# A change to a kernel

A Trainium2 kernel in raw Bass. Each change is traced through the code before it is run; then its result is given, and at the end why.

## The inputs

From the reference program:

~~~python
kernel_name = 'mk_gps_d2_gnn_r16_a26f34'
~~~

The reference program's inputs, by name, type and shape:

~~~text
x: float32 [3125, 256]
src: int32 [100000]
dst: int32 [100000]
edge_weight: float32 [100000]
L0_gnn_W_self: float32 [256, 256]
L0_gnn_W_neighbor: float32 [256, 256]
L0_gnn_bias: float32 [256]
L0_mix_W_qkv: float32 [256, 768]
L0_mix_b_qkv: float32 [768]
L0_mix_W_out: float32 [256, 256]
L0_mix_b_out: float32 [256]
L0_ffn_W1: float32 [256, 1024]
L0_ffn_b1: float32 [1024]
L0_ffn_Wg: float32 [1024, 8]
L0_ffn_bg: float32 [8]
L0_ffn_Wd: float32 [8, 1024, 256]
L0_ffn_bd: float32 [8, 256]
L1_gnn_weight: float32 [256, 256]
L1_gnn_bias: float32 [256]
L1_mix_Wq: float32 [256, 256]
L1_mix_bq: float32 [256]
L1_mix_Wk: float32 [256, 256]
L1_mix_bk: float32 [256]
L1_mix_Wv: float32 [256, 256]
L1_mix_bv: float32 [256]
L1_mix_Wo: float32 [256, 256]
L1_mix_bo: float32 [256]
L1_mix_W1: float32 [256, 1024]
L1_mix_b1: float32 [1024]
L1_mix_W2: float32 [1024, 256]
L1_mix_b2: float32 [256]
L1_mix_ln1_g: float32 [256]
L1_mix_ln1_b: float32 [256]
L1_mix_ln2_g: float32 [256]
L1_mix_ln2_b: float32 [256]
L1_ffn_Wg: float32 [256, 8]
L1_ffn_bg: float32 [8]
L1_ffn_W1: float32 [8, 256, 512]
L1_ffn_b1: float32 [8, 512]
L1_ffn_W2: float32 [8, 512, 256]
L1_ffn_b2: float32 [8, 256]
~~~

## The kernel

This version passes the check below. Parts that the changes do not touch are left out, as marked.

~~~python
import math
from contextlib import ExitStack
import concourse.bass as bass
from concourse import mybir
F32 = mybir.dt.float32
BF16 = mybir.dt.bfloat16
I32 = mybir.dt.int32
ALU = mybir.AluOpType
ACT = mybir.ActivationFunctionType
AX = mybir.AxisListType
N, E, D = 3125, 100000, 256
B = 125
NB = N // B
KC = D // 128
NT = E // B
TR, TC = 100, NT // 100
GS, GR = 8, 4
CH = GS * GR
NTP = NT + CH + 1
MAXT = NT - CH + 1
# ... lines 21 to 27 left out
G = 5
NS = NB // G
HALVES = ((0, 3 * B), (3 * B, G * B))
PT = 2 * B
MAXP = -(-N // PT)
CAP = N + PT
# ... lines 34 to 43 stand in the diff
    eng.sem_clear(sem)
class Chain:
    def __init__(self, eng, sem):
        self.eng, self.sem, self.n = eng, sem, 0
# ... lines 48 to 51 left out
    def restart(self):
        if self.n:
            self.eng.sem_clear(self.sem)
        self.n = 0
def program(nc, a, out):
    ctx = ExitStack()
    with ctx:
        def sb(name, shape, dt=F32):
            return ctx.enter_context(nc.sbuf_tensor(name, shape, dt))
        def sem(name):
            return ctx.enter_context(nc.semaphore(name))
        def pair(name):
            return [sem(name + "0"), sem(name + "1")]
# ... lines 65 to 68 left out
        feat1 = nc.dram_tensor("feat1", (N, D), F32).ap()
        rows_a = nc.dram_tensor("rows_a", (N, 2 * D), F32).ap()
        rows_b = nc.dram_tensor("rows_b", (N, 3 * D), F32).ap()
        agg_rows0 = nc.dram_tensor("agg_rows0", (N, D), F32).ap()
        agg_rows1 = nc.dram_tensor("agg_rows1", (N, D + 1), F32).ap()
        rows_x = nc.dram_tensor("rows_x", (N, D), F32).ap()
        sorted_in = nc.dram_tensor("sorted_in", (E0 * CAP, D), F32).ap()
        sorted_out = nc.dram_tensor("sorted_out", (ALLP * PT, D), F32).ap()
# ... lines 77 to 97 left out
        cum_tab = sb("cum_tab", [1, NB + 1], I32)
# ... lines 99 to 106 left out
        xg = sb("xg", [B, CH + 1, D + 1])
        oh = sb("oh", [B, CH + 1, B])
        inv_out = sb("inv_out", [B, NB])
# ... lines 110 to 112 left out
        pos_tab = sb("pos_tab", [B, 2, NB], I32)
        pos_cur = sb("pos_cur", [B, 2, G], I32)
        pos_get = [sb(f"pos_get{j}", [B, 2, G], I32) for j in range(2)]
        p_tab = sb("p_tab", [B, NB])
        p_cur = sb("p_cur", [B, G])
# ... lines 118 to 140 left out
        be = sb("be", [B, 2, D])
# ... lines 142 to 150 left out
        def cut(at, n, parts=B):
            return arena[0:parts, at:at + n]
        row_a = cut(0, 2560).rearrange("p (i n) -> p i n", i=G)
        row_b = cut(2560, 3840).rearrange("p (i n) -> p i n", i=G)
# ... lines 155 to 173 stand in the diff
        sd = sb("sd", [B, G])
        rs = sb("rs", [B, G])
# ... lines 176 to 180 left out
        def scratch(rows, at, n):
            return xg[0:rows, at:at + n, :].rearrange("p a b -> p (a b)")
        e_i32 = [scratch(TR, 4 * i, 4)[:, 0:TC * B].bitcast(I32) for i in range(2)]
        e_f32 = [scratch(TR, 8 + 4 * i, 4)[:, 0:TC * B] for i in range(3)]
# ... lines 185 to 191 stand in the diff
        range_t = scratch(NB, 0, 16)
        t_min, t_max, t_msk, t_val, t_iot = (range_t[:, NT * i:NT * i + NT] for i in range(5))
# ... lines 194 to 204 left out
        deg_full, deg_free, deg_ps_full = pair("degree_onehot_full"), pair("degree_onehot_free"), sem("degree_counted")
# ... lines 206 to 221 left out
        v_full = sem("vector_stage_full")
        ht_full = pair("hidden_full")
        act_in2, act_out2 = pair("phi_act_in"), pair("phi_act_out")
# ... lines 225 to 227 left out
        aggt_free, aggs_ready, aggs_in = sem("agg_rows_stored"), sem("step_aggs_stored"), sem("step_aggs_loaded")
        w_full, w_free = pair("expert_w_full"), pair("expert_w_free")
# ... lines 230 to 237 stand in the diff
        pos_full, scattered = sem("positions_made"), sem("rows_scattered")
        got, got_used, sum_in = pair("results_gathered"), pair("results_used"), pair("sum_rows_loaded")
        sum_full, sum_free = pair("sum_full"), pair("sum_stored")
        routes_full, tails_stored, sorted_done, out_filled = (
# ... lines 242 to 248 stand in the diff
            return ap[ds(s * (G * B), G * B), :].rearrange("(i p) d -> p i d", p=B)
        def wview(w):
            return w.rearrange("(c p) n -> p c n", p=128)
        def row(v, p=B):
            return v.partition_broadcast(p)
        def pair_rows(ap, e, t):
            if isinstance(t, int):
                return ap[t * PT + e * CAP:t * PT + e * CAP + PT, :].rearrange("(i p) d -> p i d", p=B)
            return ap[ds(t * PT + e * CAP, PT), :].rearrange("(i p) d -> p i d", p=B)
        def loads(layer, e):
            return 16 * (2, 3)[layer] * (e // 2 + 1) + 16 * 2 * (E0 // 2) * layer
        def flat(ap):
            return ap.rearrange("p a d -> p (a d)")
        ctx.enter_context(nc.allow_non_contiguous_dma(reason="bias columns and block tables, a few KB"))
# ... lines 263 to 269 stand in the diff
                sp.wait_ge(routes_full, layer + 1)
                for e in range(E0):
                    tail = sp.value_load(tail_tab[0:1, e:e + 1], min_val=CAP * e, max_val=CAP * e + N)
                    sp.dma_start(sorted_in[ds(tail, PT), :].rearrange("(i p) d -> p i d", p=B),
                                 zeros[:, :].unsqueeze(1).to_broadcast([B, PT // B, D])).then_inc(tails_stored, 16)
                sp.wait_ge(tails_stored, 16 * E0 * (layer + 1))
                sp.wait_ge((rowx_free, fout_free)[layer], 16)
                sp.wait_ge(scattered, 16 * (NB * (1, 3)[layer] + 1))
                for e in range(E0):
                    n = sp.value_load(pair_tab[0:1, e:e + 1], min_val=1, max_val=MAXP)
# ... lines 280 to 288 left out
            for i in range(5):
                sp.dma_start(x_big[:, 5 * i:5 * i + 5, :], xv[:, 5 * i:5 * i + 5, :]).then_inc(l_x, 16)
# ... lines 291 to 305 left out
            for i in range(NS):
                sp.wait_ge(feat0_full, i + 1)
                sp.dma_start(fv[:, G * i:G * i + G, :], x_big[:, G * i:G * i + G, :]).then_inc(feat0_stored, 16)
# ... lines 309 to 323 left out
            with sp.Fori(0, NS) as s:
                take(sp, xa_used)
                sp.dma_start(x1, rows(a["x"], s)).then_inc(xa_in, 16)
                sp.dma_start(y, rows(feat0, s)).then_inc(xa_in, 16)
                take(sp, rowa_full)
                sp.dma_start(rows(rows_a, s), row_a).then_inc(rowa_free, 16)
# ... lines 330 to 332 left out
            ov = sorted_out.rearrange("(g i p) d -> g p i d", p=B, i=6)
            for g in range(ALLP // 3):
                sp.dma_start(ov[g], zeros[:, :].unsqueeze(1).to_broadcast([B, 6, D])).then_inc(out_filled, 16)
            with sp.Fori(0, NS) as s:
                take(sp, rowa_used)
                sp.dma_start(row_a, rows(rows_a, s)).then_inc(rowa_in, 16)
                take(sp, aggs_ready)
                sp.dma_start(agg_s[:, :, 0:D], rows(agg_rows0, s)).then_inc(rowa_in, 16)
# ... lines 341 to 360 stand in the diff
            sp.dma_start(b1_col[:, :], a["L1_mix_b1"].rearrange("(j p) -> p j", p=128)).then_inc(l_c, 16)
# ... lines 362 to 395 stand in the diff
                    take(sp, sum_full[j])
                    sp.dma_start(rows(out, s - 2), sums[j][3]).then_inc(sum_free[j], 16)
                sp.dma_start(sums[j][0], rows(rows_x, s)).then_inc(sum_in[j], 16)
            take(sp, rowx_used)
            for j in range(2):
                sum_step(j, j)
            with sp.Fori(1, NS // 2) as p:
# ... lines 403 to 405 left out
            for j, s in ((1, NS - 2), (0, NS - 1)):
                take(sp, sum_full[j])
                sp.dma_start(rows(out, s), sums[j][3]).then_inc(sum_free[j], 16)
# ... lines 409 to 411 left out
        def _(pool):
# ... lines 413 to 440 left out
            def indices(g):
                lo = pool.value_load(lo_tab[0:1, g % NB:g % NB + 1], min_val=0, max_val=NT - 1)
                pool.tensor_copy(idx_cur[g % 2][:, :], src_i[:, ds(lo, CH)]).then_inc(idx_full, 1)
            def gather(layer, b, feat):
# ... lines 445 to 448 left out
                for k in range(GR):
# ... lines 450 to 452 left out
                    for s in range(GS * k, GS * k + GS):
                        pool.indirect_dma_start(
                            xg[:, s, 0:D], None, feat,
                            bass.IndirectOffsetOnAxis(ap=idx_cur[g % 2][:, s:s + 1], axis=0)).then_inc(xg_full[k], 16)
                with pool.Fori(0, n) as c:
                    at = nc.s_assert_within(pool.snap(lo + c + CH), 0, NTP - 1,
                                            skip_runtime_bounds_check_because="a block's last tile lies inside the table")
                    take(pool, tail_free)
                    pool.tensor_copy(idx_tail[:, :], src_i[:, ds(at, 1)]).then_inc(tail_idx, 1)
                    take(pool, tail_idx)
                    pool.indirect_dma_start(
                        xg[:, CH, 0:D], None, feat,
                        bass.IndirectOffsetOnAxis(ap=idx_tail[:, 0:1], axis=0)).then_inc(tail_full, 16)
            def expert_w(layer, e):
                if layer or e >= 2:
                    take(pool, w_free[e % 2])
                full = w_full[e % 2]
                if layer == 0:
                    pool.dma_start(wd_sb[e % 2], a["L0_ffn_Wd"][e].rearrange("(j p) d -> p j d", p=128)).then_inc(full, 16)
                    pool.dma_start(be[:, e % 2, :], row(a["L0_ffn_bd"][e])).then_inc(full, 16)
                else:
                    pool.dma_start(w1e_sb[e % 2], wview(a["L1_ffn_W1"][e])).then_inc(full, 16)
                    pool.dma_start(w2e_sb[e % 2], a["L1_ffn_W2"][e].rearrange("(j p) d -> p j d", p=128)).then_inc(full, 16)
                    pool.dma_start(be[:, e % 2, :], row(a["L1_ffn_b2"][e])).then_inc(full, 16)
# ... lines 477 to 483 left out
            def collect(s, j, dsts):
                take(pool, got_used[j])
                n = len(dsts)
                chain(pool.tensor_copy(pos_get[j][:, 0:n, :], pos_tab[:, 0:n, ds(s * G, G)]))
                chain.restart()
                for k, dst in enumerate(dsts):
                    for i in range(G):
                        pool.indirect_dma_start(
                            dst[:, i, :], None, sorted_out,
                            bass.IndirectOffsetOnAxis(ap=pos_get[j][:, k, i:i + 1], axis=0)).then_inc(got[j], 16)
            indices(0)
            for b in range(AA * NS):
                gather(0, b, feat0)
            for e in range(2):
                expert_w(0, e)
            for b in range(AA * NS, NB):
                gather(0, b, feat0)
                if b >= AA * NS + AB and (b - AA * NS) % AB == 0:
# ... lines 502 to 526 stand in the diff
                expert_w(1, e)
            take(pool, sorted_done)
            with pool.Fori(0, NS // 2) as p:
                for j in range(2):
                    collect(p * 2 + j, j, sums[j][1:3])
            collect(NS - 1, 0, sums[0][1:3])
        @block.tensor
        def _(pe):
# ... lines 535 to 540 left out
            def turn_rows(*srcs):
                for i in range(G):
                    take(pe, t_free[i % 2])
                    for n, src in enumerate(srcs):
                        for c in range(KC):
                            last = turn(ps_t[i % 2], B * (KC * n + c), src[:, i, 128 * c:128 * c + 128])
                    last.then_inc(t_act[i % 2], 1)
# ... lines 548 to 551 left out
            def at(k, i):
# ... lines 553 to 581 left out
            def aggregate(b, cols, layer, before):
                first = pe.value_load(cum_tab[0:1, ds(b, 1)], min_val=0, max_val=MAXT * NB)
                n = pe.value_load(tail_n[0:1, ds(b, 1)], min_val=1, max_val=MAXT)
                landed = (b + layer * NB + 1) * (16 * GS)
                landed = landed if isinstance(landed, int) else pe.snap(landed)
                take(pe, agg_free)
                for k in range(GR):
                    take(pe, oh_full[k])
                    pe.wait_ge(xg_full[k], landed)
# ... lines 591 to 595 left out
                with pe.Fori(0, n) as c:
                    take(pe, tail_oh_full)
                    pe.wait_ge(tail_full, pe.snap((before + first + c + 1) * 16))
                    mm(ps_agg[0:B, 0:cols], oh[:, CH, :], xg[:, CH, 0:cols], False, False, False).then_inc(tail_free, 1)
# ... lines 600 to 711 left out
            def layer0(s, more):
# ... lines 713 to 727 left out
                take(pe, v_full)
                turn_rows(y)
# ... lines 730 to 734 left out
                gates(lambda j, i: ht[:, j, B * i:B * i + B], J0)
                agg(3)
# ... lines 737 to 745 stand in the diff
                    for c in range(KC):
                        last = mm(ps_h[i % 2][0:B, :], at(c, i), wqkv1[:, c, 0:512], c == 0, c == 1)
                    last.then_inc(h_dve[i % 2], 1)
                    take(pe, y_free[i % 2])
# ... lines 750 to 755 stand in the diff
                        last = mm(ps_kv[:, 129 * c:129 * c + 129], ek[:, i, D + 128 * c:D + 128 * c + 128], v1[:, i, c, :],
                                  False, False, False)
                last.then_inc(k4_used, 1)
            with pe.Fori(0, NS - 2) as s:
                layer0(s, AB)
            layer0(NS - 2, AB - 1)
            layer0(NS - 1, 0)
# ... lines 763 to 772 stand in the diff
                    if i in stages:
                        aggregate(b + stages.index(i), D + 1, 1, total)
                agg(0)
                take(pe, v_full)
                turn_rows(row_b[:, :, 2 * D:3 * D])
                for i in range(G):
                    turned(i)
                    take(pe, h_free[i % 2])
                    for c in range(KC):
                        last = mm(ps_h[i % 2][0:B, 132 * c:132 * c + 132], at(c, i), kvd[:, c, :], True, True)
# ... lines 783 to 806 left out
            def graph(b, n):
                if n:
                    aggregate(b, D + 1, 1, total)
                take(pe, v_full)
                turn_rows(agg_s)
                for i in range(G):
                    turned(i)
                    take(pe, y_free[i % 2])
# ... lines 815 to 836 stand in the diff
        def _(act):
            chain = Chain(act, act_s)
            def copy_turned(n):
                for i in range(G):
                    take(act, t_act[i % 2])
                    chain(act.activation(t4[:, 0:n, B * i:B * i + B],
# ... lines 843 to 846 left out
            def root(o):
                take(act, act_in)
                act.activation(o, o, ACT.Sqrt).then_inc(act_out, 1)
# ... lines 850 to 863 left out
            def keep_aggregate(b, ap):
                cols = ap.shape[1]
                take(act, agg_full)
                take(act, aggt_free, 16)
                chain(act.activation(agg_t[:, 0:cols], ps_agg[0:B, 0:cols], ACT.Copy))
                act.sem_inc(agg_free, 1)
                act.dma_start(ap[ds(b * B, B), :], agg_t[:, 0:cols]).then_inc(aggt_free, 16)
                chain.restart()
            def step_ready():
                take(act, aggt_free, 16)
                act.sem_inc(aggt_free, 16)
                act.sem_inc(aggs_ready, 1)
            def experts(layer, n, b):
# ... lines 877 to 887 left out
                for e in range(E0):
                    trips = act.value_load(pair_tab[0:1, e:e + 1], min_val=1, max_val=MAXP)
                    first = act.value_load(before_tab[0:1, e:e + 1], min_val=e, max_val=ALLP - E0 + e)
                    with act.Fori(0, trips) as t:
# ... lines 892 to 901 left out
                        pair = nc.s_assert_within(act.snap(first + t), 0, ALLP - 1,
                                                  skip_runtime_bounds_check_because="ALLP pairs hold all rows")
                        act.dma_start(sorted_out[ds(pair * PT, PT), :].rearrange("(i p) d -> p i d", p=B),
                                      y_out).then_inc(yout_free, 16)
# ... lines 906 to 908 left out
            with act.Fori(0, NS) as s:
# ... lines 910 to 923 left out
                act.activation(ek[:, :, D:2 * D], ek[:, :, 0:D], ACT.Square).then_inc(k4_full, 1)
# ... lines 925 to 929 left out
            def layer0(s, more):
# ... lines 931 to 935 left out
                root(sd[:, :])
                agg(1)
                if more == AB:
                    step_ready()
# ... lines 940 to 942 left out
                exp(lt[:, :, :])
# ... lines 944 to 967 stand in the diff
                def agg(i):
                    if i in stages:
                        keep_aggregate(b + stages.index(i), agg_rows1)
                agg(0)
                copy_turned(2)
                agg(1)
                copy_turned(2)
                root(sd[:, :])
                agg(2)
                copy_turned(2)
                units(0, JF, lambda j: b1_col[:, j:j + 1], ACT.Relu)
                agg(3)
                root(sd[:, :])
                agg(4)
            def graph(b, n):
                root(sd[:, :])
                if n:
                    keep_aggregate(b, agg_rows1)
# ... lines 986 to 1004 stand in the diff
        @block.vector
        def _(dve):
            chain = Chain(dve, dve_s)
            ts, tt, stt = dve.tensor_scalar, dve.tensor_tensor, dve.scalar_tensor_tensor
            def root():
                dve.sem_inc(act_in, 1)
                take(dve, act_out)
# ... lines 1012 to 1021 left out
            def norm_sums(src):
                for i in range(G):
                    last = dve.bn_stats(bn6[:, i, :], src[:, i, :])
                chain(last)
                for i in range(G):
                    last = dve.bn_aggr(mv[:, i, :], bn6[:, i, :])
                chain(last)
            def norm(dst, src, g=None, beta=None):
                norm_sums(src)
                norm_rows(dst, src, g, beta)
            def norm_rows(dst, src, g=None, beta=None):
                chain(ts(sd[:, :], mv[:, :, 1], LN_EPS, None, ALU.add))
                root()
                chain(dve.reciprocal(rs[:, :], sd[:, :]))
                for i in range(G):
                    last = ts(dst[:, i, :], src[:, i, :], mv[:, i, 0:1], rs[:, i:i + 1], ALU.subtract, ALU.mult)
                chain(last)
                if g is not None:
                    chain(tt(dst, dst, across(g), ALU.mult))
                    chain(tt(dst, dst, across(beta), ALU.add))
# ... lines 1042 to 1130 left out
            def onehots(b, weighted):
                lo = dve.value_load(lo_tab[0:1, ds(b, 1)], min_val=0, max_val=NT - 1)
                chain.restart()
                if weighted:
                    dve.tensor_copy(w_cur[:, :], w_f[:, ds(lo, CH)])
                chain(ts(dst_cur[:, :], dst_f[:, ds(lo, CH)], base[:, ds(b, 1)], None, ALU.subtract))
                for k in range(GR):
                    take(dve, oh_free[k])
                    for s in range(GS * k, GS * k + GS):
                        if weighted:
                            last = ts(oh[:, s, :], iota[:, :], dst_cur[:, s:s + 1], w_cur[:, s:s + 1],
                                      ALU.is_equal, ALU.mult)
                        else:
                            last = ts(oh[:, s, :], iota[:, :], dst_cur[:, s:s + 1], None, ALU.is_equal)
                    last.then_inc(oh_full[k], 1)
                chain.restart()
            def tails(b, weighted):
                lo = dve.value_load(lo_tab[0:1, ds(b, 1)], min_val=0, max_val=NT - 1)
                n = dve.value_load(tail_n[0:1, ds(b, 1)], min_val=1, max_val=MAXT)
                chain.restart()
                with dve.Fori(0, n) as c:
                    at = nc.s_assert_within(dve.snap(lo + c + CH), 0, NTP - 1,
                                            skip_runtime_bounds_check_because="a block's last tile lies inside the table")
                    take(dve, tail_oh_free)
                    if weighted:
                        dve.tensor_copy(w_tail[:, :], w_f[:, ds(at, 1)])
                    chain(ts(dst_tail[:, :], dst_f[:, ds(at, 1)], base[:, ds(b, 1)], None, ALU.subtract))
                    if weighted:
                        ts(oh[:, CH, :], iota[:, :], dst_tail[:, 0:1], w_tail[:, 0:1],
                           ALU.is_equal, ALU.mult).then_inc(tail_oh_full, 1)
                    else:
                        ts(oh[:, CH, :], iota[:, :], dst_tail[:, 0:1], None, ALU.is_equal).then_inc(tail_oh_full, 1)
                    chain.restart()
# ... lines 1164 to 1172 left out
            with dve.Fori(0, NS) as s:
                take(dve, xa_in, 32)
                dve.sem_inc(v_full, 1)
                onehots(s * AA, True)
                for i in range(G):
                    take(dve, h_dve[i % 2])
                    tt(row_b[:, i, 0:512], ps_h[i % 2][0:B, :], bias0[:, 0:512], ALU.add).then_inc(h_free[i % 2], 1)
# ... lines 1180 to 1202 left out
                dve.sem_inc(v_full, 1)
# ... lines 1204 to 1223 left out
            dve.sem_inc(v_full, 1)
# ... lines 1225 to 1227 left out
            dve.sem_inc(v_full, 1)
# ... lines 1229 to 1290 left out
            def experts(layer):
                for e in range(E0):
# ... lines 1293 to 1295 left out
                    with dve.Fori(0, trips):
# ... lines 1297 to 1305 left out
                        chain.restart()
                    dve.sem_inc(w_free[e % 2], 1)
# ... lines 1308 to 1315 stand in the diff
                        onehots(s * AB + AA * NS + i, True)
                    if 0 < i < more:
                        tails(s * AB + AA * NS + i, True)
                def degs(i):
                    if more:
                        degrees(s * (10 * DT) + i * (2 * DT))
                if more:
                    tails(s * AB + AA * NS, True)
                degs(0)
                take(dve, rowa_in, 32)
                dve.sem_inc(v_full, 1)
                take(dve, rowx_free, 16)
                each(lambda i: tt(x1[:, i, :], ps_y[i % 2][0:B, 0:D], row_a[:, i, 0:D], ALU.add), y_dve, y_free)
                dve.sem_inc(rowx_full, 1)
# ... lines 1330 to 1333 left out
                landed = s * (16 * G) + 16
                dve.wait_ge(scattered, landed if isinstance(s, int) else dve.snap(landed))
                dve.tensor_copy(p_cur[:, 0:1], ones[0:B, 0:1])
                norm(y, x1)
                dve.sem_inc(v_full, 1)
# ... lines 1339 to 1351 left out
                chain(tt(lt[:, :, :], lt[:, :, :], wide(st[:, 3, :]), ALU.mult))
                first_max(lt[:, :, :], gate[:, :, :])
                dve.sem_inc(v_full, 1)
                chain(tt(lu[:, :, :], lt[:, :, :], gate[:, :, :], ALU.mult))
                chain(dve.tensor_reduce(st[:, 0, :], lu[:, :, :], AX.X, ALU.add))
                chain(dve.tensor_copy(p_tab[:, ds(s * G, G)], st[:, 0, :]))
                chain(dve.tensor_copy(lu[:, :, :], gate[:, :, :]))
                degs(3)
                positions(s, (lu[:, :, :],))
# ... lines 1361 to 1391 stand in the diff
                    take(dve, h_dve[i % 2])
                    tt(row_a[:, i, :], ps_h[i % 2][0:B, :], bias1[:, 0:512], ALU.add).then_inc(h_free[i % 2], 1)
                    take(dve, y_dve[i % 2])
                    last = tt(v1[:, i, :, 0:128], ps_y[i % 2][0:B, 0:D].rearrange("p (c n) -> p c n", c=2),
# ... lines 1396 to 1399 left out
                dve.sem_inc(y_free[0], 1)
# ... lines 1401 to 1422 stand in the diff
            layer0(NS - 2, AB - 1)
            layer0(NS - 1, 0)
            take(dve, deg_ps_full)
            chain(ts(inv_out[:, :], ps_kv[0:B, 0:NB], 1.0, None, ALU.max))
            root()
            chain(dve.reciprocal(inv_out[:, :], inv_out[:, :]))
# ... lines 1429 to 1448 stand in the diff
            chain(dve.memset(kvd[:, :, :], 0.0))
            for h in range(4):
                p = slice(DH * h, DH * h + DH)
# ... lines 1452 to 1454 left out
            chain(last)
# ... lines 1456 to 1468 stand in the diff
                dve.sem_inc(v_full, 1)
                for i in range(G):
# ... lines 1471 to 1474 left out
                    for c in range(KC):
                        last = tt(y[:, i, 128 * c:128 * c + 128].rearrange("p (h n) -> p h n", h=4),
                                  num[:, c, 0:128].rearrange("p (h n) -> p h n", h=4),
                                  lt[:, i, 4 * c:4 * c + 4].unsqueeze(2).to_broadcast([B, 4, DH]), ALU.mult)
                    if i < G - 1:
                        last.then_inc(h_free[i % 2], 1)
                chain(last)
# ... lines 1482 to 1488 stand in the diff
                norm(x1, x1, bc[:, 3, :], bc[:, 4, :])
                dve.sem_inc(v_full, 1)
                hots(3)
                each(lambda i: tt(y[:, i, :], ps_y[i % 2][0:B, 0:D], x1[:, i, :], ALU.add), y_dve, y_free)
                chain(tt(y, y, across(bc[:, 2, :]), ALU.add))
# ... lines 1494 to 1507 stand in the diff
                for i in range(G):
                    last = ts(agg_s[:, i, 0:D], agg_s[:, i, 0:D], rs[:, i:i + 1], None, ALU.mult)
# ... lines 1510 to 1533 stand in the diff
                dve.sem_inc(t_free[0], 1)
                first_max(lg[:, :, :], lt[:, :, :])
                chain(stt(out=lg[:, :, :], in0=lt[:, :, :], scalar=-3.0e38, in1=lg[:, :, :], op0=ALU.mult, op1=ALU.add))
                first_max(lg[:, :, :], lu[:, :, :])
# ... lines 1538 to 1559 stand in the diff
                if not first:
                    take(dve, sum_free[j], 16)
                landed = (p + 1) * (32 * G) + (16 * NB if j == 0 else 0)
                dve.wait_ge(got[j], landed if isinstance(p, int) else dve.snap(landed))
                chain(tt(o, resid, one, ALU.add))
                chain(tt(o, o, two, ALU.add))
                dve.sem_inc(sum_full[j], 1)
                if not last:
                    dve.sem_inc(got_used[j], 1)
                chain.restart()
            for j in range(2):
                sum_step(0, j, True, False)
            with dve.Fori(1, NS // 2) as p:
# ... lines 1573 to 1594 left out
~~~

## The check

Each version is built for the chip and then run in the instruction-level simulator with its race detector on. The run must end, and the outputs must be finite and agree with the reference within bounds. A version can fail by a data race, a semaphore race, a deadlock, NaN or inf, wrong values, a read of memory that it has not written, or a refusal by the build. The simulator fills memory that was never written with NaN and refuses most reads of bytes that still belong to an earlier tile. The race detector takes semaphore waits and drains, with what follows from them, as order. Queue order serves between TensorE's matmuls and transposes, except in the row-tile case below; on another engine it does not order a compute instruction's write after an earlier compute instruction's read, whatever the distance. It also counts as data races, when nothing orders them, two engines on one PSUM bank and 32-partition quadrant, reads included; two matmuls from different row tiles of one tiling mode into one bank and quadrant; and two Pool instructions in which different Q7 cores both read or both write the same 16 partitions, the cores being counted from each operand's start partition. A wait on an engine's compute instruction covers its earlier compute instructions. Most reads of SBUF or PSUM bytes last written under another tensor's name are refused, padding included.

## Change 1, to the kernel above

~~~diff
--- before.py
+++ after.py
@@ -34,10 +34,8 @@
 ALLP = 2 * N // PT + E0
 DT = 20
 AA, AB = 2, 4
-FOUR, TWO, AG = (0, 2, 3, 4), (2, 3), 3
-AC = 2 * len(FOUR)
-AP = len(TWO) + AG
-AR = NB - AC - AP * (NS - 2)
+MIX, MIX_LAST = (1, 2, 3), (0, 1, 2, 3)
+AP = len(MIX) + 1
 ds = bass.ds
 def take(eng, sem, n=1):
     eng.wait_ge(sem, n)
@@ -155,19 +153,24 @@
         x1, y, f_out = (cut(n, 1280).rearrange("p (i n) -> p i n", i=G) for n in (6400, 7680, 8960))
         x_in = cut(8960, PT // B * D).rearrange("p (i n) -> p i n", i=2)
         y_out = cut(8960 + PT // B * D, PT // B * D).rearrange("p (i n) -> p i n", i=2)
-        t4 = cut(10240, 2500, 128).rearrange("p (k n) -> p k n", k=4)
-        ht = cut(12740, 5000, 128).rearrange("p (j n) -> p j n", j=8)
-        ek = cut(12740, 2560).rearrange("p (i n) -> p i n", i=G)
-        v1 = cut(15300, G * 258).rearrange("p (i c n) -> p i c n", i=G, c=2)
-        t4f = cut(12740, 512, 128)
-        bv_rows = cut(13252, 250, 128).rearrange("p (c n) -> p c n", c=2)
+        t4 = sb("t4", [128, 2500])[:, :].rearrange("p (k n) -> p k n", k=4)
+        ht = cut(12800, 5000, 128).rearrange("p (j n) -> p j n", j=8)
+        ek = cut(12800, 2560).rearrange("p (i n) -> p i n", i=G)
+        v1 = cut(15360, G * 258).rearrange("p (i c n) -> p i c n", i=G, c=2)
+        t4f = cut(12800, 512, 128)
+        bv_rows = cut(13312, 250, 128).rearrange("p (c n) -> p c n", c=2)
         sums = [(x1, y, row_a[:, :, 0:D], f_out),
                 tuple(xg[0:B, G * k:G * k + G, 0:D] for k in range(4))]
         x_big = cut(0, 6400).rearrange("p (b d) -> p b d", b=NB)
+        h_big = x_big
+        n_big = cut(6400, 6400).rearrange("p (b d) -> p b d", b=NB)
+        y_big = xg[0:B, 0:NB, 0:D]
+        msg = [cut(12800 + 1280 * j, 1280).rearrange("p (i n) -> p i n", i=G) for j in range(2)]
+        q1 = cut(2560, 1280).rearrange("p (i n) -> p i n", i=G)
         agg_t = sb("agg_t", [B, D + 1])
         b_tmp = agg_t[:, 0:D]
-        agg_s = sb("agg_s", [B, G, D + 1])
-        kvf = cut(17740, 512, 128)
+        agg_s = cut(10240, G * (D + 1)).rearrange("p (i n) -> p i n", i=G)
+        kvf = cut(17800, 512, 128)
         st = sb("st", [B, 12, G])
         bn6 = sb("bn6", [B, G, 6])
         mv = sb("mv", [B, G, 2])
@@ -185,7 +188,7 @@
         dig_lo, dig_hi = (cut(2560 + i * (NT // 2), NT // 2).bitcast(BF16) for i in range(2))
         oh_lo = [cut(2560 + NT + i * (DT * B // 2), DT * B // 2).bitcast(BF16)
                  .rearrange("p (l t) -> p l t", t=DT) for i in range(2)]
-        oh_hi = [cut(18300 + i * (DT * NB // 2), DT * NB // 2).bitcast(BF16)
+        oh_hi = [cut(18360 + i * (DT * NB // 2), DT * NB // 2).bitcast(BF16)
                  .rearrange("p (l t) -> p l t", t=DT) for i in range(2)]
         iota_t = cut(8960, DT * B // 2).bitcast(BF16).rearrange("p (l t) -> p l t", t=DT)
         src_lo, src_hi = cut(2560 + NT, NT), cut(2560 + 2 * NT, NT)
@@ -230,8 +233,7 @@
         xa_in, xa_used = sem("x_rows_loaded"), sem("x_rows_used")
         rowa_full, rowa_free, rowa_in, rowa_used = (
             sem(n) for n in ("row_a_full", "row_a_stored", "row_a_loaded", "row_a_used"))
-        rowb_full, rowb_free, rowb_in, rowb_used = (
-            sem(n) for n in ("row_b_full", "row_b_stored", "row_b_loaded", "row_b_used"))
+        rowb_in, rowb_used = sem("row_b_loaded"), sem("row_b_used")
         q_full, q_free, phi_full = sem("queries1_full"), sem("queries1_stored"), sem("phi_full")
         rowx_full, rowx_free, rowx_in, rowx_used = (
             sem(n) for n in ("resid_full", "resid_stored", "resid_loaded", "resid_used"))
@@ -242,7 +244,10 @@
             sem(n) for n in ("routes_made", "tails_stored", "results_stored", "results_filled"))
         xin_full, xin_free, yout_full, yout_free = (
             sem(n) for n in ("sorted_rows_loaded", "sorted_rows_used", "results_full", "results_out"))
-        fout_full, fout_free, fout_ok = sem("f_out_full"), sem("f_out_stored"), sem("f_out_free")
+        fout_full, fout_free = sem("f_out_full"), sem("f_out_stored")
+        nodes_full, nodes_stored = sem("nodes1_full"), sem("nodes1_stored")
+        msg_full, msg_stored = sem("messages1_full"), sem("messages1_stored")
+        aggs_used = sem("step_aggs_used")
         loop_a_done, loop_b_done = sem("loop_a_done"), sem("loop_b_done")
         dve_s, act_s = sem("vector_steps"), sem("scalar_steps")
         def rows(ap, s):
@@ -263,7 +268,7 @@
         block = ctx.enter_context(nc.Block())
         @block.sync
         def _(sp):
-            for s in (rowa_free, rowb_free, rowx_free, yout_free, aggt_free, q_free):
+            for s in (rowa_free, rowx_free, yout_free, aggt_free, q_free):
                 sp.sem_inc(s, 16)
             sp.sem_inc(xin_free, 1)
             def sorted_rows(layer):
@@ -341,20 +346,13 @@
                 take(sp, rowx_full)
                 sp.dma_start(rows(rows_x, s), x1).then_inc(rowx_free, 16)
             sorted_rows(0)
-            def residual(s):
-                take(sp, rowx_used)
-                sp.dma_start(x1, rows(rows_x, s)).then_inc(rowx_in, 16)
-            def project1(s, more):
-                take(sp, rowb_full)
-                sp.dma_start(rows(rows_b[:, 0:2 * D], s), row_b[:, :, 0:2 * D]).then_inc(rowb_free, 16)
-                take(sp, fout_full)
-                sp.dma_start(rows(feat1, s), f_out).then_inc(fout_free, 16)
-                if more:
-                    residual(s + 1)
-                take(sp, q_full)
-                sp.dma_start(rows(rows_b[:, 2 * D:3 * D], s), row_b[:, :, 2 * D:3 * D]).then_inc(q_free, 16)
-            residual(0)
-            project1(0, True)
+            for s in range(NS):
+                sp.wait_ge(msg_full, s + 1)
+                sp.dma_start(rows(feat1, s), msg[s % 2]).then_inc(msg_stored, 16)
+            by_part = lambda ap: ap.rearrange("(b p) d -> p b d", p=B)
+            sp.wait_ge(nodes_full, NS)
+            sp.dma_start(by_part(rows_b[:, 0:D]), h_big).then_inc(nodes_stored, 16)
+            sp.dma_start(by_part(rows_b[:, D:2 * D]), n_big).then_inc(nodes_stored, 16)
             sp.dma_start(wn[:, :, :], wview(a["L1_gnn_weight"])).then_inc(l_c, 16)
             sp.dma_start(wo[:, :, :], wview(a["L1_mix_Wo"])).then_inc(l_c, 16)
             sp.dma_start(w_h[:, :, :], wview(a["L1_mix_W1"])).then_inc(l_c, 16)
@@ -362,34 +360,30 @@
             sp.dma_start(w2m, a["L1_mix_W2"].rearrange("(j p) n -> p j n", p=128)).then_inc(l_c, 16)
             sp.dma_start(wg[:, 0:KC, :], wview(a["L1_ffn_Wg"])).then_inc(l_c, 16)
             sp.dma_start(bg_bc[:, :], row(a["L1_ffn_bg"])).then_inc(l_c, 16)
-            with sp.Fori(1, NS - 1) as s:
-                project1(s, True)
-            project1(NS - 1, False)
+            with sp.Fori(0, NS) as s:
+                take(sp, q_full)
+                sp.dma_start(rows(rows_b[:, 2 * D:3 * D], s), q1).then_inc(q_free, 16)
             take(sp, loop_b_done)
             for i, n in enumerate(("L1_gnn_bias", "L1_mix_bo", "L1_mix_b2", "L1_mix_ln1_g", "L1_mix_ln1_b",
                                    "L1_mix_ln2_g", "L1_mix_ln2_b")):
                 sp.dma_start(bc[:, i, :], row(a[n])).then_inc(l_bc, 16)
-            def mixer(s):
+            def nodes_in(s):
                 take(sp, rowb_used)
                 sp.dma_start(row_b, rows(rows_b, s)).then_inc(rowb_in, 16)
-                take(sp, rowx_full)
-                sp.dma_start(rows(rows_x, s), x1).then_inc(rowx_free, 16)
-            def graph(s):
-                take(sp, rowx_used)
-                take(sp, fout_free, 16)
-                sp.dma_start(f_out, rows(rows_x, s)).then_inc(aggs_in, 16)
+            def aggregates_in(s):
                 take(sp, aggs_ready)
+                take(sp, aggs_used)
                 sp.dma_start(agg_s[:, :, :], rows(agg_rows1, s)).then_inc(aggs_in, 16)
+            def result_out(s):
                 take(sp, fout_full)
                 sp.dma_start(rows(rows_x, s), f_out).then_inc(fout_free, 16)
-            with sp.Fori(0, 2) as s:
-                mixer(s)
-            with sp.Fori(0, NS - 2) as p:
-                mixer(p + 2)
-                graph(p)
-            sp.wait_ge(rowx_free, 16)
-            for s in range(NS - 2, NS):
-                graph(s)
+            nodes_in(0)
+            with sp.Fori(0, NS - 1) as p:
+                aggregates_in(p)
+                nodes_in(p + 1)
+                result_out(p)
+            aggregates_in(NS - 1)
+            result_out(NS - 1)
             sorted_rows(1)
             def sum_step(s, j):
                 if not (isinstance(s, int) and s < 2):
@@ -502,25 +496,23 @@
                     scatter(1, y)
             scatter(1, y)
             scatter(1, y)
+            pool.wait_ge(rowx_free, 16)
+            for s in range(NS):
+                pool.dma_start(h_big[:, G * s:G * s + G, :], rows(rows_x, s)).then_inc(rowx_in, 16)
             for e in range(2, E0):
                 expert_w(0, e)
             take(pool, sorted_done)
-            def feat1_landed():
-                take(pool, fout_free, 16)
-                pool.sem_inc(fout_ok, 1)
-            pool.sem_inc(fout_ok, 1)
-            collect(0, 0, (y,))
-            with pool.Fori(1, NS) as s:
-                collect(s, 0, (y,))
-                feat1_landed()
-            feat1_landed()
-            for b in range(AC + AP):
+            for i in range(NB):
+                pool.indirect_dma_start(
+                    y_big[:, i, :], None, sorted_out,
+                    bass.IndirectOffsetOnAxis(ap=pos_tab[:, 0, i:i + 1], axis=0)).then_inc(got[0], 16)
+            pool.wait_ge(msg_stored, 16 * NS)
+            for b in range(NB):
                 gather(1, b, feat1)
-            for e in range(2):
-                expert_w(1, e)
-            for b in range(AC + AP, NB):
-                gather(1, b, feat1)
-                if b < AC + AP * (NS - 2) and (b - AC) % AP == 0 or b >= AC + AP * (NS - 2):
+                if b == NS:
+                    for e in range(2):
+                        expert_w(1, e)
+                if b >= NS + AP + 1 and (b - NS - 1) % AP == 0:
                     scatter(2, row_a[:, :, D:2 * D])
             scatter(2, row_a[:, :, D:2 * D])
             for e in range(2, E1):
@@ -737,9 +729,9 @@
                 ranks()
                 if more:
                     degrees()
-            def project1():
-                take(pe, v_full)
-                turn_rows(row_b[:, :, D:2 * D])
+            def project1(s):
+                pe.wait_ge(nodes_full, s + 1)
+                turn_rows(n_big[:, G * s:G * s + G, :])
                 for i in range(G):
                     turned(i)
                     take(pe, h_free[i % 2])
@@ -750,6 +742,7 @@
                     for c in range(KC):
                         last = mm(ps_y[i % 2][0:B, 0:D], at(c, i), wqkv1[:, c, 512:768], c == 0, c == 1)
                     last.then_inc(y_dve[i % 2], 1)
+                aggregate(s, D + 1, 1, total)
                 take(pe, phi_full)
                 for i in range(G):
                     for c in range(KC):
@@ -763,10 +756,10 @@
             zero(ps_kv, NB, False, True).then_inc(deg_ps_full, 1)
             experts(0, lambda e: w_h, lambda e: wd_sb[e % 2], J0)
             zero(ps_kv, 258, True, False)
-            with pe.Fori(0, NS):
-                project1()
+            total = pe.value_load(cum_tab[0:1, NB:NB + 1], min_val=NB, max_val=MAXT * NB)
+            for s in range(NS):
+                project1(s)
             zero(ps_kv, 258, False, True).then_inc(sums_full, 1)
-            total = pe.value_load(cum_tab[0:1, NB:NB + 1], min_val=NB, max_val=MAXT * NB)
             pe.wait_ge(l_c, 16 * 7)
             def mixer(b, stages):
                 def agg(i):
@@ -815,22 +808,16 @@
                     for c in range(KC):
                         last = mm(ps_y[i % 2][0:B, 0:D], at(c, i), wn[:, c, :], c == 0, c == 1)
                     last.then_inc(y_dve[i % 2], 1)
-                if n > 1:
-                    aggregate(b + 1, D + 1, 1, total)
                 take(pe, v_full)
                 turn_rows(row_a[:, :, D:2 * D])
                 for i in range(G):
                     turned(i)
                 gates(lambda j, i: at(j, i), KC)
-                if n > 2:
-                    aggregate(b + 2, D + 1, 1, total)
                 ranks()
-            with pe.Fori(0, 2) as s:
-                mixer(s * len(FOUR), FOUR)
-            with pe.Fori(0, NS - 2) as p:
-                mixer(p * AP + AC, TWO)
-                graph(p * AP + (AC + len(TWO)), AG)
-            graph(NB - AR, AR)
+            with pe.Fori(0, NS - 1) as p:
+                mixer(p * AP + NS, MIX)
+                graph(p * AP + (NS + len(MIX)), 1)
+            mixer(NB - len(MIX_LAST), MIX_LAST)
             graph(NB, 0)
             experts(1, lambda e: w1e_sb[e % 2], lambda e: w2e_sb[e % 2], J1)
         @block.scalar
@@ -944,24 +931,23 @@
                 agg(3)
                 if 0 < more < AB:
                     step_ready()
-            def project1(more):
+            def project1(s):
                 copy_turned(2)
                 for n in (1, 0):
                     take(act, act_in2[n])
                     x = ek[:, :, D * n:D * n + D]
                     act.activation(x, x, ACT.Exp).then_inc(act_out2[n], 1)
-                if more:
-                    root(sd[:, :])
+                keep_aggregate(s, agg_rows1)
             with act.Fori(0, NS - 2) as s:
                 layer0(s, AB)
             layer0(NS - 2, AB - 1)
             layer0(NS - 1, 0)
             root(inv_out[:, :])
             experts(0, J0, lambda e, j: b1_col[:, j:j + 1])
-            root(sd[:, :])
-            with act.Fori(0, NS - 1):
-                project1(True)
-            project1(False)
+            with act.Fori(0, NS):
+                root(sd[:, :])
+            with act.Fori(0, NS) as s:
+                project1(s)
             act.wait_ge(l_c, 16 * 7)
             act.wait_ge(l_l1, 16 * 7)
             def mixer(b, stages):
@@ -986,19 +972,12 @@
                 copy_turned(2)
                 exp(row_a[:, :, D:2 * D])
                 root(sd[:, :])
-                if n > 1:
-                    keep_aggregate(b + 1, agg_rows1)
                 copy_turned(2)
-                if n > 2:
-                    keep_aggregate(b + 2, agg_rows1)
-            with act.Fori(0, 2) as s:
-                mixer(s * len(FOUR), FOUR)
-            with act.Fori(0, NS - 2) as p:
-                mixer(p * AP + AC, TWO)
+            with act.Fori(0, NS - 1) as p:
+                mixer(p * AP + NS, MIX)
                 step_ready()
-                graph(p * AP + (AC + len(TWO)), AG)
-            step_ready()
-            graph(NB - AR, AR)
+                graph(p * AP + (NS + len(MIX)), 1)
+            mixer(NB - len(MIX_LAST), MIX_LAST)
             step_ready()
             graph(NB, 0)
             experts(1, J1, lambda e, j: b1e_col[:, e, j:j + 1])
@@ -1308,8 +1287,6 @@
                 take(dve, yout_free, 16)
                 dve.sem_inc(yout_free, 16)
                 dve.sem_inc(sorted_done, 1)
-                dve.sem_inc(got_used[0], 1)
-                dve.sem_inc(rowx_used, 1)
             def layer0(s, more):
                 def hots(i):
                     if 0 < i < more or i == AB == more:
@@ -1361,31 +1338,24 @@
                 degs(4)
                 hots(4)
                 chain.restart()
-            def result0(s):
-                landed = (s + 1) * (16 * G)
-                if not isinstance(s, int):
-                    landed = dve.snap(landed)
-                take(dve, rowx_in, 16)
-                take(dve, rowb_free, 16)
-                chain(dve.tensor_copy(p_cur[:, :], p_tab[:, ds(s * G, G)]))
-                dve.wait_ge(got[0], landed)
-                for i in range(G):
-                    last = stt(out=row_b[:, i, 0:D], in0=y[:, i, :], scalar=p_cur[:, i:i + 1], in1=x1[:, i, :],
-                               op0=ALU.mult, op1=ALU.add)
-                chain(last)
-                dve.sem_inc(got_used[0], 1)
-                dve.sem_inc(rowx_used, 1)
-                norm_sums(row_b[:, :, 0:D])
-            def norm0():
-                norm_rows(row_b[:, :, D:2 * D], row_b[:, :, 0:D])
-                dve.sem_inc(v_full, 1)
-                dve.sem_inc(rowb_full, 1)
-            def messages1(s):
-                take(dve, fout_ok)
-                iv = inv_out[:, ds(s * G, G)].unsqueeze(2).to_broadcast([B, G, D])
-                chain(tt(f_out, row_b[:, :, D:2 * D], iv, ALU.mult))
-                dve.sem_inc(fout_full, 1)
-            def project1(s, more):
+            def nodes1(s):
+                at = slice(G * s, G * s + G)
+                h, n = h_big[:, at, :], n_big[:, at, :]
+                dve.wait_ge(rowx_in, 16 * (s + 1))
+                dve.wait_ge(got[0], 16 * G * (s + 1))
+                for i in range(G):
+                    last = stt(out=h[:, i, :], in0=y_big[:, G * s + i, :], scalar=p_tab[:, G * s + i:G * s + i + 1],
+                               in1=h[:, i, :], op0=ALU.mult, op1=ALU.add)
+                chain(last)
+                norm(n, h)
+                dve.sem_inc(nodes_full, 1)
+                if s >= 2:
+                    dve.wait_ge(msg_stored, 16 * (s - 1))
+                iv = inv_out[:, at].unsqueeze(2).to_broadcast([B, G, D])
+                chain(tt(msg[s % 2], n, iv, ALU.mult))
+                dve.sem_inc(msg_full, 1)
+                chain.restart()
+            def project1(s):
                 take(dve, k4_used)
                 dve.memset(v1[:, :, :, 128:129], 1.0)
                 for i in range(G):
@@ -1401,22 +1371,18 @@
                 for n in (1, 0):
                     chain(ts(ek[:, :, D * n:D * n + D], row_a[:, :, D * n:D * n + D], 0.0, None, ALU.min))
                     dve.sem_inc(act_in2[n], 1)
-                if more:
-                    result0(s + 1)
                 take(dve, act_out2[1])
                 chain(stt(out=ek[:, :, D:2 * D], in0=row_a[:, :, D:2 * D], scalar=0.0, in1=ek[:, :, D:2 * D],
                           op0=ALU.max, op1=ALU.add))
                 dve.sem_inc(phi_full, 1)
-                if more:
-                    norm0()
                 take(dve, q_free, 16)
                 take(dve, act_out2[0])
-                chain(stt(out=row_b[:, :, 2 * D:3 * D], in0=row_a[:, :, 0:D], scalar=0.0, in1=ek[:, :, 0:D],
+                chain(stt(out=q1, in0=row_a[:, :, 0:D], scalar=0.0, in1=ek[:, :, 0:D],
                           op0=ALU.max, op1=ALU.add))
                 dve.sem_inc(q_full, 1)
-                if more:
-                    messages1(s + 1)
                 chain.restart()
+                tails(s, False)
+                onehots(s + 1, False)
             onehots(AA * NS, True)
             with dve.Fori(0, NS - 2) as s:
                 layer0(s, AB)
@@ -1429,20 +1395,16 @@
             routes(1)
             experts(0)
             dve.sem_inc(k4_used, 1)
-            result0(0)
-            norm0()
-            messages1(0)
-            chain.restart()
-            with dve.Fori(0, NS - 1) as s:
-                project1(s, True)
-            project1(NS - 1, False)
+            for s in range(NS):
+                nodes1(s)
+            onehots(0, False)
+            dve.wait_ge(nodes_stored, 32)
+            dve.wait_ge(msg_stored, 16 * NS)
+            with dve.Fori(0, NS) as s:
+                project1(s)
             take(dve, k4_used)
             take(dve, q_free, 16)
-            take(dve, got_used[0])
-            take(dve, rowx_used)
             take(dve, sums_full)
-            take(dve, rowb_free, 16)
-            take(dve, fout_ok)
             dve.sem_inc(loop_b_done, 1)
             dve.sem_inc(rowb_used, 1)
             dve.sem_inc(fout_free, 16)
@@ -1456,13 +1418,13 @@
             chain.restart()
             dve.wait_ge(l_c, 16 * 7)
             dve.wait_ge(l_bc, 16 * 7)
-            def mixer(b, stages):
+            def mixer(b, stages, more):
                 def hots(i):
                     if i in stages[1:]:
                         onehots(b + stages.index(i), False)
                     if i in stages:
                         tails(b + stages.index(i), False)
-                    if i == stages[-1] + 1:
+                    if more and i == stages[-1] + 1:
                         onehots(b + len(stages), False)
                 hots(0)
                 take(dve, rowb_in, 16)
@@ -1482,7 +1444,6 @@
                 dve.sem_inc(h_free[0], 1)
                 dve.sem_inc(v_full, 1)
                 hots(1)
-                take(dve, rowx_free, 16)
                 each(lambda i: tt(x1[:, i, :], ps_y[i % 2][0:B, 0:D], row_b[:, i, D:2 * D], ALU.add), y_dve, y_free)
                 chain(tt(x1, x1, across(bc[:, 1, :]), ALU.add))
                 hots(2)
@@ -1494,14 +1455,13 @@
                 hots(4)
                 norm(y, y, bc[:, 5, :], bc[:, 6, :])
                 chain(tt(x1, y, row_b[:, :, 0:D], ALU.add))
-                dve.sem_inc(rowx_full, 1)
                 dve.sem_inc(rowb_used, 1)
                 hots(5)
                 chain.restart()
             def graph(s, b, n):
                 if n:
                     tails(b, False)
-                take(dve, aggs_in, 32)
+                take(dve, aggs_in, 16)
                 chain(ts(sd[:, :], agg_s[:, :, D], 1.0, None, ALU.max))
                 root()
                 chain(dve.reciprocal(rs[:, :], sd[:, :]))
@@ -1510,24 +1470,19 @@
                 chain(last)
                 dve.sem_inc(v_full, 1)
                 each(lambda i: tt(row_a[:, i, 0:D], ps_y[i % 2][0:B, 0:D], bc[:, 0, :], ALU.add), y_dve, y_free)
+                dve.sem_inc(aggs_used, 1)
                 landed = s * (32 * G) + 16 * (NB + 1)
                 dve.wait_ge(scattered, landed if isinstance(s, int) else dve.snap(landed))
                 chain(ts(row_a[:, :, D:2 * D], row_a[:, :, 0:D], 0.0, None, ALU.min))
                 dve.sem_inc(act_in, 1)
-                if n > 1:
-                    onehots(b + 1, False)
-                    tails(b + 1, False)
                 take(dve, act_out)
                 chain(stt(out=row_a[:, :, 0:D], in0=row_a[:, :, 0:D], scalar=0.0, in1=row_a[:, :, D:2 * D],
                           op0=ALU.max, op1=ALU.add))
-                chain(stt(out=f_out, in0=row_a[:, :, 0:D], scalar=-1.0, in1=f_out, op0=ALU.add, op1=ALU.add))
+                take(dve, fout_free, 16)
+                chain(stt(out=f_out, in0=row_a[:, :, 0:D], scalar=-1.0, in1=x1, op0=ALU.add, op1=ALU.add))
                 dve.sem_inc(fout_full, 1)
                 norm(row_a[:, :, D:2 * D], f_out)
                 dve.sem_inc(v_full, 1)
-                dve.sem_inc(rowx_used, 1)
-                if n > 2:
-                    onehots(b + 2, False)
-                    tails(b + 2, False)
                 take(dve, ps_full)
                 pg = ps_t[0][0:B, 0:8 * G].rearrange("p (i e) -> p i e", i=G)
                 chain(tt(lg[:, :, :], pg, bg_bc[:, :].unsqueeze(1).to_broadcast([B, G, 8]), ALU.add))
@@ -1538,22 +1493,20 @@
                 chain(tt(gate[:, :, :], lt[:, :, :], lu[:, :, :], ALU.add))
                 dve.sem_inc(v_full, 1)
                 positions(s, (lt[:, :, :], lu[:, :, :]))
-                if n and not isinstance(b, int):
+                if n:
                     onehots(b + n, False)
                 chain.restart()
-            onehots(0, False)
-            dve.sem_inc(rowx_used, 1)
-            with dve.Fori(0, 2) as s:
-                mixer(s * len(FOUR), FOUR)
-            with dve.Fori(0, NS - 2) as p:
-                mixer(p * AP + AC, TWO)
-                graph(p, p * AP + (AC + len(TWO)), AG)
-            graph(NS - 2, NB - AR, AR)
+            dve.sem_inc(aggs_used, 1)
+            with dve.Fori(0, NS - 1) as p:
+                mixer(p * AP + NS, MIX, True)
+                graph(p, p * AP + (NS + len(MIX)), 1)
+            mixer(NB - len(MIX_LAST), MIX_LAST, False)
             graph(NS - 1, NB, 0)
-            take(dve, rowx_used)
             routes(2)
             experts(1)
-            dve.sem_inc(got_used[1], 1)
+            dve.sem_inc(rowx_used, 1)
+            for j in range(2):
+                dve.sem_inc(got_used[j], 1)
             def sum_step(p, j, first, last):
                 resid, one, two, o = sums[j]
                 take(dve, sum_in[j], 16)
~~~

### Trace

1. The hunks, in order.
- Constants: `MIX=(1,2,3)`, `MIX_LAST=(0,1,2,3)`, `AP=4` replace the old split.
- Layout: `t4` becomes its own tensor and `agg_s` moves to arena 10240..11525. `ht`/`ek` start at 12800, `v1` at 15360, `kvf` at 17800, `oh_hi` at 18360..18860. `h_big` is 0..6400, `n_big` 6400..12800, `y_big` lies in `xg`, `msg` 12800..15360, `q1` 2560..3840.
- Semaphores: `rowb_full`, `rowb_free` and `fout_ok` go. `nodes_full`, `nodes_stored`, `msg_full`, `msg_stored` and `aggs_used` come.
- SP: five message stores, two whole-node stores, query stores, then `nodes_in`/`aggregates_in`/`result_out`.
- Pool: five loads of `rows_x` on `rowx_in`, 25 result gathers on `got[0]`, then layer 1 gathers and a new scatter schedule.
- PE and Act: `project1(s)` gains `aggregate`/`keep_aggregate`, and the mixer/graph loops are rescheduled.
- DVE: `nodes1`, the new `project1`, the new `mixer`/`graph` loops, final increments.

2. Layout. `n_big` ends at 12800 and `msg` begins there. `ht` ends at 17800, where `kvf` begins; `kvf` ends at 18312, before 18360. The highest word moves from 18800 to 18860. The arena's size is on a line left out, so whether 60 more words fit cannot be told. `t4` adds 10000 bytes and `agg_s` releases 5140, a net 4860, and the total cannot be formed.

3. Is `h_big` loaded too early? `pool.wait_ge(rowx_free, 16)` comes after five `scatter(1, y)` calls (b = 14, 18, 22, plus two). The last follows `positions(4)`, which DVE reaches after its own `take(dve, rowx_free, 16)` of step 4. The count is therefore cleared first, and only step 4's store can meet the wait. PE's degree matmuls on `oh_lo` (inside 2560..6400) end in step 3, before the PE results that DVE consumes in step 4. The experts' printed buffers (`x_in`, `y_out`, `ht`) lie outside 0..6400.

4. `y_big` in `xg`. Gathers start after `sorted_done`, when layer 0's aggregation is over. Columns 0:256 only are written, so column D keeps what it held. Layer 1 gathers follow `pool.wait_ge(msg_stored, 16 * NS)`, which requires all five `nodes1` calls. Closed.

5. Node and message reuse. `project1` writes `row_a`, `q1` and `ek` only after `nodes_stored` is 32 and `msg_stored` is 80. Both are full counts: two DMAs and five DMAs. Row order agrees: block b = 5s+i holds rows 125b+p in both `rows` and `by_part`.

6. Aggregation schedule. `project1` does blocks 0..4, with `onehots(0)` before the loop and `onehots(s+1)` at its end, so 5 is ready. p=0: mixer 5, 6, 7, graph 8, then `onehots(9)`. p=3: 17, 18, 19, graph 20, then 21. The last mixer does 21..24 without a further onehot. Is step 3's aggregate complete at its `step_ready`? It needs 15..19, and 19 is the mixer's last. Step 4 needs up to 24, also done.
In `project1`, PE's aggregate waits for `tails(s)`, which DVE reaches without needing PE's later `k4_used`. No cycle there. Stage 1 exists in Act's `agg(1)` and DVE's `hots(1)`; PE's `agg(1)` is among lines left out.

7. Scatter and weights. Scatters fall at b = 10, 14, 18, 22 and after the loop: five. Gather 10 needs aggregate 9, after graph 0's positions. Graph 1 waits for 160 + 416 and scatter 0 is already issued by then. `expert_w(1)` after gather 5 comes once aggregate 4 has begun freeing `xg`, hence after project1's weight reads.

8. Other counts. `aggs_used`: six increments, five takes. `fout_free`: DVE seeds 16, five takes, and the last store meets `sorted_rows(1)`. `rowx_used`: one increment, one take. `got[0]` ends layer 0 at 25 × 16 = 400, which matches `16 * NB` in `sum_step`. `w_free` leaves one per parity for `expert_w(1)`. All close.

9. The partial waits in `nodes1`. Pool issues five loads in a row, all `.then_inc(rowx_in, 16)`, with no wait between. DVE uses `dve.wait_ge(rowx_in, 16 * (s + 1))`. For s=0 the wait is 16 while the five loads add 80 in all. Can loads 1 to 4 supply part of that 16? The Trainium skill's DMA page says each engine of a transfer posts its own +1 and that a wait for 16·(k+1) can pass before DMA k has landed when two in flight share a semaphore. It asks for one semaphore per in-flight slot. Here nothing holds load 1 back until DVE has seen load 0.

10. The same question for `got[0]`. 25 indirect gathers go out ungated; DVE waits for 80, 160, 240, 320, 400. The old `collect` took `got_used[0]` before each batch of five, so its wait was always for everything issued. That gate is gone here. At s=0, 20 later gathers can contribute to 80.

11. `msg_stored`. At s=2 DVE waits for 16 before rewriting `msg[0]`. Stores 0 and 1 may both be outstanding, since SP issues store 1 on `msg_full` ≥ 2 alone. Increments from store 1 can meet the wait while store 0 still reads `msg[0]`. The waits for 80 on `rowx_in` and `msg_stored` and for 400 on `got[0]` are for everything.

12. Does the kept code show that such counts are accepted? `xg_full[k]` has one semaphore for each group, `sum_in`, `got` and `w_full` are pairs, and the printed constant-table waits are for totals. `l_x` receives five loads, but its waits are left out. No printed line shows a partial wait with later DMAs in flight on that semaphore. Queue order alone does not help: the skill states that completion is not FIFO per issuing engine.

13. Weighing. Schedule, counts and buffer reuse close as far as printed. The open fault is partial counts on shared semaphores: first `rowx_in` ≥ 16 with five loads issued, then `got[0]` ≥ 80, then `msg_stored` ≥ 16. Different increments can meet each of them, which is a semaphore race, ahead of the data race it allows. The arena's 60 extra words stay unknown. Should the detector count the DMAs of one queue as ordered, the version would pass, so the forecast is not firm.

Verdict before the run: it fails with a semaphore race (chance of passing: 42 in 100).

### Result

The version failed with a semaphore race.

~~~text
SemaphoreRace: DVE (I-19600) waits for semaphore $211 results_gathered0 >= 80, which can be met by Pool (I-5165) (incremented it to 16), Pool (I-5168) (incremented it to 32), Pool (I-5171) (incremented it to 48), Pool (I-5174) (incremented it to 64), Pool (I-5177) (incremented it to 80) and also by Pool (I-5207) (incremented it to 240), Pool (I-5210) (incremented it to 256), Pool (I-5213) (incremented it to 272), Pool (I-5216) (incremented it to 288), Pool (I-5219) (incremented it to 304): on hardware the wait may pass after either.
~~~

## Trying a fix

Step 10 found this: `results_gathered0` is `got[0]`, and the increments to 240 through 304 belong to its fifteenth to nineteenth gathers, which can meet DVE's 80 as well as the first five. Full counts are needed here, and for `rowx_in` and `msg_stored` of steps 9 and 11.

~~~diff
--- before.py
+++ after.py
@@ -1342,6 +1342,6 @@
                 at = slice(G * s, G * s + G)
                 h, n = h_big[:, at, :], n_big[:, at, :]
-                dve.wait_ge(rowx_in, 16 * (s + 1))
-                dve.wait_ge(got[0], 16 * G * (s + 1))
+                dve.wait_ge(rowx_in, 16 * NS)
+                dve.wait_ge(got[0], 16 * NB)
                 for i in range(G):
                     last = stt(out=h[:, i, :], in0=y_big[:, G * s + i, :], scalar=p_tab[:, G * s + i:G * s + i + 1],
@@ -1351,5 +1351,5 @@
                 dve.sem_inc(nodes_full, 1)
                 if s >= 2:
-                    dve.wait_ge(msg_stored, 16 * (s - 1))
+                    dve.wait_ge(msg_stored, 16 * s)
                 iv = inv_out[:, at].unsqueeze(2).to_broadcast([B, G, D])
                 chain(tt(msg[s % 2], n, iv, ALU.mult))
~~~

Waits for 80 on `rowx_in` and 400 on `got[0]` count every increment then issued; `collect` adds more only after `got_used[0]`. At `nodes1(s)`, exactly s message stores can have been issued, so 16·s is full, and SP needs nothing later from DVE to supply it. Pool issues all loads and gathers without waiting for `nodes1`, so no cycle appears. The remaining risk is a data race or semaphore race in the rescheduled aggregation, which the first stop may have hidden. Chance of passing: 66 in 100.

The patched version passed the check.

The run confirms that the full counts remove the reported race; the patched version was not run on a chip. It cures the fault with more order than needed, so "Full counts are needed here" is false: one semaphore per group of five would keep `nodes1(0)` overlapping later gathers. The `rowx_in` and `msg_stored` edits were not tested alone. "All loads and gathers" is too wide: it holds for the five loads on `rowx_in` and the 25 gathers on `got[0]`, but layer 1's `gather` calls and the `expert_w(1, e)` loads come after the wait for `msg_stored`, and so after `nodes1`.

## Why change 1 failed

A wait for at least a count races with an increment that may still be in flight, that can help to meet it in place of a counted one, and that is ordered neither after the wait nor after the counted increments. The message gives this case.

Before change 1, `collect` began with `take(pool, got_used[j])`. DVE seeded `got_used[0]` once in each `experts` call and otherwise raised it only after using a batch, so one batch was outstanding.

The race could give wrong values on a chip (not run). The DMA page says a shared count can fill from a later DMA's early engine completions before an earlier DMA has landed, with stale reads observed on trn2. Here `stt` could read stale `y_big` rows.

The trace in hindsight. The forecast was right, and step 10 decided it.

Step 13's "first `rowx_in` ≥ 16" is not borne out as the order of failure: DVE meets that wait earlier, yet the message names `results_gathered0`. Why it was not reported is not settled, and neither is whether `msg_stored` ≥ 16 would have been.

Step 13's "Different increments can meet each of them" needs a limit: a later increment is safe if it is ordered after the counted ones. The result settles that doubt for the gathers that the message lists; it does not settle it for `rowx_in` or `msg_stored`. The patched version waits for all that has been issued on each of the three, so none of these doubts remains there. Steps 2, 3, 6, 7, 8 and 12 rested partly on left-out lines, among them the body of `scatter` and the value of `E0`.

To carry over. When a change replaces gated batches of DMAs by one ungated run on the same semaphore, check each wait for less than the full count: later DMAs still in flight can supply it unless they are ordered after the awaited ones, each awaited group has its own semaphore, the next group is held back, or the wait is raised to the full count.
